# A change to a kernel

A Trainium2 kernel in raw Bass. Each change is traced through the code before it is run; then its result is given, and at the end why.

## The inputs

From the reference program:

~~~python
kernel_name = 'mk_adj_preln_d2_adj_r2_b6a19b'
~~~

The reference program's inputs, by name, type and shape:

~~~text
x: float32 [64, 128, 384]
adj: float32 [64, 128, 128]
L0_gnn_Wq: float32 [384, 384]
L0_gnn_Wk: float32 [384, 384]
L0_gnn_Wv: float32 [384, 384]
L0_gnn_bv: float32 [384]
L0_gnn_Wo: float32 [384, 384]
L0_gnn_bo: float32 [384]
L1_gnn_W_left: float32 [2, 384, 384]
L1_gnn_W_right: float32 [2, 384, 384]
L1_gnn_W_lin: float32 [2, 384, 384]
L1_gnn_b_lin: float32 [2, 384]
L1_gnn_ln_a: float32 [2, 384]
L1_gnn_ln_b: float32 [2, 384]
~~~

## The kernel

This version passes the check below. Parts that the changes do not touch are left out, as marked.

~~~python
from contextlib import ExitStack
import concourse.bass as bass
from concourse import mybir
ALU = mybir.AluOpType
ACT = mybir.ActivationFunctionType
F32 = mybir.dt.float32
F32R = mybir.dt.float32r
F16 = mybir.dt.float16
I32 = mybir.dt.int32
P = 128
H = 384
C = H // P
G = 2
T = G * P
NH = 12
D = H // NH
HC = P // D
DA = D + 1
HL = H + 2
L = 2
HI, LO = 0, 1
LN_EPS = 1e-5
GNN_EPS = 1e-3
SUM_EPS = 1e-10
# ... lines 25 to 31 stand in the diff
def w_right(l):
    return 5 + 3 * l
# ... lines 34 to 61 stand in the diff
    assert x_d.shape[1] == P and x_d.shape[2] == H and NG % 2 == 0
    with ExitStack() as ctx:
        def sb(name, shape, dt=F32):
# ... lines 65 to 76 stand in the diff
        lower = sb("lower", [P, P])
        bias_rows = sb("bias_rows", [P, H], F32R)
        pick = sb("pick", [P, 3, P], F32R)
        bo_all = sb("bo_all", [P, H])
        lna_all = sb("lna_all", [P, H])
        lnb_all = sb("lnb_all", [P, H])
        lna_col = sb("lna_col", [P, C])
        lnb_col = sb("lnb_col", [P, C])
        x_sb = sb("x_sb", [P, 2, G, H])
        adj_sb = sb("adj_sb", [P, 2, G, P])
# ... lines 87 to 89 left out
        q3 = sb("q3", [3 * D, NH, T], F16)
        k3 = sb("k3", [3 * D, NH, T], F16)
        v2 = sb("v2", [P, 2, G, NH, DA], F16)
        prob = sb("prob", [P, G, NH, P])
        pT = sb("pT", [P, 2, NH, P], F16)
        o_sb = sb("o_sb", [P, G, H])
        oT = sb("oT", [P, 2, C, P], F32R)
        x1 = sb("x1", [P, 2, G, H])
        rmax = sb("rmax", [P, G, NH])
        nmax = sb("nmax", [P, G, NH])
        row0 = sb("row0", [P, G, NH])
        rinv = sb("rinv", [P, G, NH])
# ... lines 102 to 104 left out
        hl = sb("hl", [P, 2, G, HL], F32R)
# ... lines 106 to 109 left out
        dT = sb("dT", [P, 2, G, P], F32R)
        c_sb = sb("c_sb", [P, G, H])
        mask = sb("mask", [P, G, 2, P])
        adjT = sb("adjT", [P, G, P])
        stats = {k: sb(f"stats_{k}", [P, G, 6]) for k in ("ln1", "ln2", "gnn")}
        mv = {k: sb(f"mv_{k}", [P, G, 2]) for k in ("ln1", "ln2", "gnn")}
        newton = {k: sb(f"newton_{k}", [P, 3, G]) for k in ("ln1", "ln2", "gnn")}
        inv = {k: sb(f"inv_{k}", [P, G]) for k in ("ln1", "ln2", "gnn")}
# ... lines 118 to 137 stand in the diff
        s_out = [sem("out0"), sem("out1")]
        hx_pick = work[:, 0:3 * P].rearrange("p (b q) -> p b q", b=3)
        ones_zeros = work[:, 3 * P:3 * P + 4 * G].rearrange("p (s g k) -> p s g k", s=2, g=G)
        def ge(eng, s, value):
# ... lines 142 to 175 stand in the diff
                    k = offset + ahead
                    if isinstance(first, int):
                        if 0 <= first + k < NG:
# ... lines 179 to 203 stand in the diff
                sp.dma_start(prob[:, m % 2, 0:C * C, :].rearrange("p (c a) b -> p c (a b)", c=C),
                             w_d[m].rearrange("(c p) o -> p c o", p=P)).then_inc(s_wload[m % 2], 16)
            def stack(dst, s, first, parts):
                for a in range(HC):
                    for r, part in enumerate(parts):
# ... lines 209 to 216 stand in the diff
                elif step == "a_qk2":
                    wait_drained(sp, "QK2", g)
                    stack(k3, s_k3, C, (HI, HI, LO))
                elif step == "b_ln1":
                    ge(sp, s_y, g + 1)
                    sp.dma_start(out_d[bass.ds(g * G, G), :, :].rearrange("g p h -> p g h"), x1[:, p, :, :]).then_inc(s_out[p], 16)
            walk(sp, run)
            for p in range(2):
                sp.wait_ge(s_out[p], 16 * (NG // 2))
        STACKED = 16 * 3 * HC
        @block.tensor
        def _(pe):
            def split_mm(out, pairs, first=True, last=True):
                n = 0
                for lhsT, rhs in pairs:
                    mm = pe.matmul(out, lhsT, rhs, start=(first and n == 0), stop=(last and n == len(pairs) - 1))
                    n += 1
                return mm
            def transposes(job, g, src, chunks):
                wait_bank(pe, job, g)
                for n, c in enumerate(chunks):
# ... lines 238 to 251 stand in the diff
                split_mm(bank(job)[:, 0:H], pairs).then_inc(full(job), 1)
            def run(step, g, p, n):
                if step == "a_t1":
                    ge(pe, s_xn1, g + 1)
                    transposes("T1a", g, xn1, (0, 1))
                    transposes("T1b", g, xn1, (2,))
                elif step[:4] == "a_qk":
                    k = int(step[4])
# ... lines 260 to 286 stand in the diff
                    ge(pe, s_exp, G * C * g + j * C + c + 1)
                    wait_bank(pe, job, g)
                    for a in range(HC):
                        mm = pe.transpose(bank(job)[:, a * P:(a + 1) * P], prob[:, j, c * HC + a, :], ident[:, :])
                    mm.then_inc(full(job), 1)
                elif step[:4] == "a_pv":
                    j = int(step[4])
                    job = f"PV{j}"
                    if j == 0:
                        wait_drained(pe, "V0", g)
                        wait_drained(pe, "V1", g)
# ... lines 298 to 300 left out
                    for h in range(NH):
                        for n, (a, b) in enumerate(PARTS):
                            mm = pe.matmul(bank(job)[:, h * DA:(h + 1) * DA], pT[:, a, h, :], v2[:, b, j, h, :],
                                           start=(h == 0 and n == 0), stop=(n == 2), skip_group_check=True)
                    mm.then_inc(full(job), 1)
                elif step[:4] == "a_ot":
                    j = int(step[4])
                    job = f"OT{j}"
                    wait_drained(pe, f"PV{j}", g)
                    wait_bank(pe, job, g)
                    for c in range(C):
                        mm = pe.transpose(bank(job)[:, c * P:(c + 1) * P], o_sb[:, j, c * P:(c + 1) * P], ident[:, :])
                    mm.then_inc(full(job), 1)
# ... lines 314 to 321 left out
                elif step == "b_at":
                    ge(pe, s_adjin[p], 16 * (n + 1))
                    wait_bank(pe, "AT", g)
                    for j in range(G):
                        mm = pe.transpose(bank("AT")[:, j * P:(j + 1) * P], adj_sb[:, p, j, :], ident[:, :])
                    mm.then_inc(full("AT"), 1)
                elif step[:3] == "b_n":
                    l, k = int(step[3]), int(step[4])
                    if k == 0 and l == 0:
                        wait_drained(pe, "T2a", g)
                        wait_drained(pe, "T2b", g)
                    if k == 0 and l == 1:
                        ge(pe, s_h1lo, g + 1)
                    outs = [(m(l), c) for m in (w_left, w_right) for c in range(C)][2 * k:2 * k + 2]
# ... lines 336 to 339 left out
                elif step[:3] == "b_u":
# ... lines 341 to 344 left out
                    wait_bank(pe, job, g)
                    for j in range(G):
                        tok = slice(j * P, (j + 1) * P)
                        mm = split_mm(bank(job)[:, j * 2 * P:(j + 1) * 2 * P],
# ... lines 349 to 361 stand in the diff
                    transposes("HTb", g, c_sb, (2,))
            pe.wait_ge(s_gconst, 1)
            walk(pe, run)
        @block.scalar
        def _(act):
            for m in range(NW):
                act.wait_ge(s_wload[m % 2], 16 * (m // 2 + 1))
# ... lines 369 to 382 stand in the diff
                    for j in range(G):
                        z = act.activation(xn1[:, j, :], x_sb[:, p, j, :], ACT.Relu, bias=shift["ln1"][:, j:j + 1], scale=inv["ln1"][:, j:j + 1])
                    z.then_inc(s_xn1, 1)
                elif step == "a_t1":
                    hi("T1a", g, hA[:, HI, 0:2, :], 2 * T, "p (c t) -> p c t", c=2)
                    hi("T1b", g, hA[:, HI, 2, :], T)
                elif step[:4] == "a_qk":
                    k = int(step[4])
                    hi(f"QK{k}", g, qk[:, HI, 2 * k:2 * k + 2, :], 2 * T, "p (c t) -> p c t", c=2)
                elif step[:3] == "a_v":
# ... lines 393 to 403 stand in the diff
                elif step[:4] == "a_ot":
# ... lines 405 to 410 stand in the diff
                    z.then_inc(s_xn2, 1)
                elif step == "a_t2":
                    hi("T2a", g, h0[:, HI, 0:2, :], 2 * T, "p (c t) -> p c t", c=2)
                    hi("T2b", g, h0[:, HI, 2, :], T)
                elif step == "b_at":
                    hi("AT", g, adjT[:, :, :], T, "p (g i) -> p g i", g=G)
# ... lines 417 to 420 left out
                elif step[:4] == "b_hl":
                    l, j = int(step[4]), int(step[5])
                    hi(f"HL{l}{j}", g, hl[:, HI, j, 0:H], H)
                elif step[:3] == "b_u":
                    l = int(step[3])
                    ge(act, s_w, L * g + l + 1)
                    act.activation(wu, wu, ACT.Exp, scale=1 / TEMPER).then_inc(s_e, 1)
# ... lines 428 to 441 stand in the diff
                    z.then_inc(s_z, 1)
                elif step == "b_ht":
                    for job, chunks in (("HTa", (0, 1)), ("HTb", (2,))):
                        wait_filled(act, job, g)
                        for n, c in enumerate(chunks):
                            r = act.activation(hx[:, c, :], bank(job)[:, n * T:(n + 1) * T], ACT.Relu, bias=lnb_col[:, c:c + 1], scale=lna_col[:, c:c + 1])
                        r.then_inc(free(job), 1)
            walk(act, run)
        @block.vector
        def _(dve):
            for m in range(NW):
                dve.wait_ge(s_whi, m + 1)
                dve.scalar_tensor_tensor(out=W[:, m, LO, :, :], in0=prob[:, m % 2, 0:C * C, :].rearrange("p (c a) b -> p c (a b)", c=C),
                                         scalar={WQ: Q_SCALE, WK: K_SCALE}.get(m, 1.0), in1=W[:, m, HI, :, :].bitcast(F32),
# ... lines 456 to 515 stand in the diff
                elif step[:4] == "a_qk":
                    k = int(step[4])
                    lo(f"QK{k}", g, qk[:, LO, 2 * k:2 * k + 2, :], qk[:, HI, 2 * k:2 * k + 2, :], 2 * T, "p (c t) -> p c t", c=2)
                elif step[:3] == "a_v":
# ... lines 520 to 539 stand in the diff
                    lo(f"P{j}{c}", g, pT[:, LO, hs, :], pT[:, HI, hs, :], HC * P, "p (h q) -> p h q", h=HC)
                elif step[:4] == "a_pv":
# ... lines 542 to 554 stand in the diff
                elif step[:4] == "a_ot":
                    j = int(step[4])
                    lo(f"OT{j}", g, oT[:, LO, :, :], oT[:, HI, :, :], H, "p (c q) -> p c q", c=C)
                elif step[:4] == "a_wo":
                    j = int(step[4])
                    job = f"WO{j}"
                    if j == 0:
                        ge(dve, s_xbo, g + 1)
                        ge(dve, s_out[p], 16 * n)
                    wait_filled(dve, job, g)
                    dve.tensor_tensor(x1[:, p, j, :], bank(job)[:, 0:H], x_sb[:, p, j, :], ALU.add).then_inc(free(job), 1)
# ... lines 566 to 572 stand in the diff
                elif step == "b_at":
                    wait_hi(dve, "AT", g)
                    dve.tensor_tensor(mask[:, :, 0, :], bank("AT")[:, 0:T].rearrange("p (g i) -> p g i", g=G),
                                      upper[:, :].unsqueeze(1).to_broadcast([P, G, P]), ALU.mult).then_inc(free("AT"), 1)
# ... lines 577 to 580 left out
                elif step[:4] == "b_hl":
                    l, j = int(step[4]), int(step[5])
                    lo(f"HL{l}{j}", g, hl[:, LO, j, 0:H], hl[:, HI, j, 0:H], H)
                elif step[:3] == "b_u":
                    l = int(step[3])
                    job = f"U{l}"
                    if l == 0:
                        wait_drained(dve, "AT", g)
                        ge(dve, s_mr, g + 1)
# ... lines 590 to 605 stand in the diff
                        dve.scalar_tensor_tensor(out=x1[:, p, :, :], in0=flat, scalar=0.0, in1=x1[:, p, :, :],
                                                 op0=ALU.max, op1=ALU.add).then_inc(s_y, 1)
                elif step == "b_ht":
# ... lines 609 to 625 stand in the diff
            pool.memset(upper[:, :], 1.0).then_inc(s_setup, 1)
            pool.memset(lower[:, :], 1.0).then_inc(s_setup, 1)
            pool.wait_ge(s_setup, 3)
# ... lines 629 to 634 left out
            pool.memset(v2[:, HI, :, :, D:DA], 1.0).then_inc(s_setup, 1)
            pool.memset(v2[:, LO, :, :, D:DA], 0.0).then_inc(s_setup, 1)
            pool.memset(ones_zeros, 0.0).then_inc(s_setup, 1)
# ... lines 638 to 643 stand in the diff
            for dst, src in ((bo_all[:, :], bo_d), (lna_all[:, :], lna_d[1]), (lnb_all[:, :], lnb_d[1])):
                pool.dma_start(dst, src.unsqueeze(0).to_broadcast([P, H])).then_inc(s_cload, 16)
            for dst, src in ((lna_col, lna_d[0]), (lnb_col, lnb_d[0])):
                for c in range(C):
                    pool.dma_start(dst[:, c:c + 1], src[c * P:(c + 1) * P].rearrange("(p a) -> p a", a=1)).then_inc(s_cload, 16)
# ... lines 649 to 656 left out
            def run(step, g, p, n):
                if step == "a_t1":
                    ge(pool, s_xn1, g + 1)
                    pool.tensor_tensor(x_sb[:, p, :, :], x_sb[:, p, :, :], bo_all[:, :].unsqueeze(1).to_broadcast([P, G, H]), ALU.add).then_inc(s_xbo, 1)
                elif step == "b_at":
                    wait_drained(pool, "AT", g)
                    if not (isinstance(g, int) and g == 0):
                        wait_drained(pool, "U1", g - 1)
                    pool.tensor_tensor(mask[:, :, 1, :], adj_sb[:, p, :, :], lower[:, :].unsqueeze(1).to_broadcast([P, G, P]), ALU.mult).then_inc(s_mr, 1)
                elif step[:3] == "b_u":
                    l = int(step[3])
                    wait_drained(pool, f"U{l}", g)
                    pool.tensor_tensor(wu, tu[:, :, 0, :], tu[:, :, 1, :], ALU.add).then_inc(s_w, 1)
                    ge(pool, s_e, L * g + l + 1)
                    pool.tensor_tensor(wu, wu, adjT[:, :, :], ALU.mult).then_inc(s_d, 1)
                    ge(pool, s_dhi, L * g + l + 1)
                    pool.tensor_tensor(dT[:, LO, :, :], wu, dT[:, HI, :, :].bitcast(F32), ALU.subtract).then_inc(s_dlo, 1)
                elif step == "b_ht":
                    ge(pool, s_h1hi, g + 1)
                    pool.tensor_tensor(h1[:, LO, :, :], hx, h1[:, HI, :, :].bitcast(F32), ALU.subtract).then_inc(s_h1lo, 1)
                elif step == "b_ln1":
                    ge(pool, s_z, L * g + 2)
                    pool.tensor_tensor(c_sb[:, :, :], c_sb[:, :, :], lna_all[:, :].unsqueeze(1).to_broadcast([P, G, H]), ALU.mult).then_inc(s_za, 1)
                    ge(pool, s_za, g + 1)
                    pool.tensor_tensor(c_sb[:, :, :], c_sb[:, :, :], lnb_all[:, :].unsqueeze(1).to_broadcast([P, G, H]), ALU.add).then_inc(s_zb, 1)
# ... lines 682 to 703 left out
~~~

## The check

Each version is built for the chip and then run in the instruction-level simulator with its race detector on. The run must end, and the outputs must be finite and agree with the reference within bounds. A version can fail by a data race, a semaphore race, a deadlock, NaN or inf, wrong values, a read of memory that it has not written, or a refusal by the build. The simulator fills memory that was never written with NaN and refuses most reads of bytes that still belong to an earlier tile.

## Change 1, to the kernel above

~~~diff
--- before.py
+++ after.py
@@ -25,7 +25,7 @@
 Q_SCALE = H ** -0.5 / 2 * 8
 K_SCALE = 1 / 8
 TEMPER = H ** 0.5
-RSQRT_MAGIC = 1597463007.0
+TINY = 1e-30
 WQ, WK, WV, WO = range(4)
 def w_left(l):
     return 4 + 3 * l
@@ -34,28 +34,26 @@
 def w_lin(l):
     return 6 + 3 * l
 NW = 4 + 3 * L
-A_JOBS = ["T1a", "T1b", "QK0", "QK1", "QK2", "V0", "V1", "S00", "S01", "S02", "S10", "S11", "S12",
-          "P00", "P01", "P02", "PV0", "OT0", "WO0", "P10", "P11", "P12", "PV1", "OT1", "WO1",
-          "T2a", "T2b"]
-B_JOBS = ["AT", "N00", "N01", "N02", "HL00", "HL01", "U0", "C00", "C01", "HTa", "HTb",
-          "N10", "N11", "N12", "HL10", "HL11", "U1", "C10", "C11"]
-A_BANKS = 5
-B_BANKS = 3
-A_HI = [j for j in A_JOBS if j[0] != "S" and j[:2] not in ("PV", "WO")]
-B_HI = [j for j in B_JOBS if j[0] in "NA" or j[:2] == "HL"]
+RINGS = {
+    "a_head": (3, ["T1a", "T1b", "QK0", "QK1", "QK2", "V0", "V1", "S00", "S01", "S02", "S10", "S11", "S12"]),
+    "a_tail": (3, ["P00", "P01", "P02", "PV0", "OT0", "P10", "P11", "P12", "WO0", "PV1", "OT1", "WO1", "T2a", "T2b"]),
+    "b": (2, ["AT", "N00", "N01", "N02", "U0", "HL00", "HL01", "C00", "C01", "HTa", "HTb",
+              "N10", "N11", "N12", "U1", "HL10", "HL11", "C10", "C11"]),
+}
+HI_JOBS = {
+    "a_head": ["T1a", "T1b", "QK0", "QK1", "QK2", "V0", "V1"],
+    "a_tail": ["P00", "P01", "P02", "OT0", "P10", "P11", "P12", "OT1", "T2a", "T2b"],
+    "b": ["AT", "N00", "N01", "N02", "HL00", "HL01", "N10", "N11", "N12", "HL10", "HL11"],
+}
 ORDER = [
-    ("a_ln1", 1), ("b_at", 0), ("b_n00", 0), ("b_n01", 0), ("a_t1", 1), ("b_n02", 0),
-    ("a_qk0", 1), ("b_hl00", 0), ("a_qk1", 1), ("b_hl01", 0), ("a_qk2", 1), ("b_u0", 0),
-    ("a_v0", 1), ("a_v1", 1), ("b_c00", 0), ("b_c01", 0), ("b_ln0", 0),
-    ("a_s00", 1), ("a_s01", 1), ("a_s02", 1), ("b_ht", 0), ("a_s10", 1), ("a_s11", 1), ("a_s12", 1),
-    ("a_p00", 1), ("a_p01", 1), ("a_p02", 1), ("a_pv0", 1), ("b_n10", 0), ("a_ot0", 1),
-    ("b_n11", 0), ("a_wo0", 1), ("a_p10", 1), ("a_p11", 1), ("a_p12", 1), ("b_n12", 0),
-    ("a_pv1", 1), ("b_hl10", 0), ("a_ot1", 1), ("b_hl11", 0), ("a_wo1", 1), ("b_u1", 0),
-    ("a_ln2", 1), ("b_c10", 0), ("b_c11", 0), ("b_ln1", 0), ("a_t2", 1),
+    ("b_at", 0), ("ld_adj", 2), ("b_n00", 0), ("a_p00", 1), ("a_p01", 1), ("a_p02", 1), ("b_n01", 0), ("a_pv0", 1),
+    ("b_n02", 0), ("a_ot0", 1), ("b_u0", 0), ("a_p10", 1), ("a_p11", 1), ("a_p12", 1), ("a_wo0", 1),
+    ("b_hl00", 0), ("a_pv1", 1), ("b_hl01", 0), ("a_ln1", 2), ("b_c0", 0), ("b_ln0", 0),
+    ("a_ot1", 1), ("a_t1", 2), ("a_wo1", 1), ("ld_x", 3), ("a_qk0", 2), ("a_ln2", 1), ("a_qk1", 2), ("a_qk2", 2), ("b_ht", 0),
+    ("a_v0", 2), ("a_t2", 1), ("a_v1", 2), ("b_n10", 0), ("b_n11", 0), ("b_n12", 0), ("b_u1", 0),
+    ("a_s0", 2), ("b_hl10", 0), ("a_s1", 2), ("b_hl11", 0), ("b_c1", 0), ("b_ln1", 0),
 ]
 CONST_LOADS = 2 + 3 + 2 * C
-LINKS_A = 2 * (2 + 2 + 9 + 1) + 4 * G
-LINKS_B = L * (2 + 2 + 9 + 3) + L * G
 AHEAD = max(ahead for _, ahead in ORDER)
 def build(nc, x_d, adj_d, w_d, bias_d, bo_d, lna_d, lnb_d, out_d):
     NG = x_d.shape[0] // G
@@ -65,12 +63,10 @@
             return ctx.enter_context(nc.sbuf_tensor(name, shape, dt))
         def sem(name):
             return ctx.enter_context(nc.semaphore(name))
-        banks_a = [ctx.enter_context(nc.psum_tensor(f"bank_a{i}", [P, 512], F32)) for i in range(A_BANKS)]
-        banks_b = [ctx.enter_context(nc.psum_tensor(f"bank_b{i}", [P, 512], F32)) for i in range(B_BANKS)]
-        full_a = [sem(f"full_a{i}") for i in range(A_BANKS)]
-        free_a = [sem(f"free_a{i}") for i in range(A_BANKS)]
-        full_b = [sem(f"full_b{i}") for i in range(B_BANKS)]
-        free_b = [sem(f"free_b{i}") for i in range(B_BANKS)]
+        banks = {r: [ctx.enter_context(nc.psum_tensor(f"bank_{r}{i}", [P, 512], F32)) for i in range(n)] for r, (n, _) in RINGS.items()}
+        full_sems = {r: [sem(f"full_{r}{i}") for i in range(n)] for r, (n, _) in RINGS.items()}
+        free_sems = {r: [sem(f"free_{r}{i}") for i in range(n)] for r, (n, _) in RINGS.items()}
+        hi_sems = {r: sem(f"hi_{r}") for r in RINGS}
         W = sb("weights", [P, NW, 2, C, H], F32R)
         ident = sb("ident", [P, P])
         upper = sb("upper", [P, P])
@@ -118,20 +114,24 @@
         shift = {k: sb(f"shift_{k}", [P, G]) for k in ("ln1", "ln2", "gnn")}
         sums = sb("sums", [P, G])
         rsum = sb("rsum", [P, G])
-        carrier = sb("carrier", [P, 1])
+        eps_cols = sb("eps_cols", [P, 2])
+        eps_col = {LN_EPS: eps_cols[:, 0:1], TINY: eps_cols[:, 1:2]}
+        carrier = sb("carrier", [P, 3 + G * C])
         s_wload = [sem("wload0"), sem("wload1")]
         s_setup = sem("setup")
+        s_setup_dve = sem("setup_vector")
         s_carrier = sem("carrier")
+        s_eps = sem("eps")
         s_whi, s_wlo, s_const, s_cload, s_gconst = (sem(n) for n in ("w_hi", "w_lo", "consts", "const_load", "gp_consts"))
         s_xin = [sem("x_in0"), sem("x_in1")]
         s_adjin = [sem("adj_in0"), sem("adj_in1")]
-        s_chain_a = sem("vector_chain_a")
         s_ln1, s_xn1, s_ln2, s_xn2, s_xbo = (sem(n) for n in ("ln1_stats", "xn1", "ln2_stats", "xn2", "x_plus_bo"))
-        s_hi_a = sem("hi_a")
         s_q3, s_k3 = sem("q3_in"), sem("k3_in")
         s_max, s_exp = sem("row_max"), sem("exps")
-        s_chain_b = sem("vector_chain_b")
-        s_hi_b = sem("hi_b")
+        chain = {k: sem(f"chain_{k}") for k in ("ln1", "ln2", "gnn", "pv", "sum")}
+        s_var = {k: sem(f"var_{k}") for k in ("ln1", "ln2", "gnn")}
+        s_ln = {k: sem(f"log_{k}") for k in ("ln1", "ln2", "gnn")}
+        s_guess = {k: sem(f"guess_{k}") for k in ("ln1", "ln2", "gnn")}
         s_mr, s_w, s_e, s_d, s_dhi, s_dlo = (sem(n) for n in ("mask_right", "u_sum", "exp_u", "delta", "delta_hi", "delta_lo"))
         s_rsum, s_lnb, s_z, s_h1hi, s_h1lo = (sem(n) for n in ("row_sum_inv", "gnn_stats", "normed", "h1_hi", "h1_lo"))
         s_za, s_zb, s_y = sem("scaled"), sem("shifted"), sem("result")
@@ -142,34 +142,34 @@
             if isinstance(value, int) and value <= 0:
                 return
             eng.wait_ge(s, value)
-        def ring(job, stage):
-            jobs, n = (A_JOBS, A_BANKS) if stage == "a" else (B_JOBS, B_BANKS)
-            at = jobs.index(job)
-            uses = len(range(at % n, len(jobs), n))
-            return at % n, at // n, uses
-        def stage_of(job):
-            return "a" if job in A_JOBS else "b"
+        def ring(job):
+            for r, (n, jobs) in RINGS.items():
+                if job in jobs:
+                    at = jobs.index(job)
+                    return r, at % n, at // n, len(range(at % n, len(jobs), n))
         def bank(job):
-            s = stage_of(job)
-            return (banks_a if s == "a" else banks_b)[ring(job, s)[0]]
+            r, at, _, _ = ring(job)
+            return banks[r][at]
         def full(job):
-            s = stage_of(job)
-            return (full_a if s == "a" else full_b)[ring(job, s)[0]]
+            r, at, _, _ = ring(job)
+            return full_sems[r][at]
         def free(job):
-            s = stage_of(job)
-            return (free_a if s == "a" else free_b)[ring(job, s)[0]]
+            r, at, _, _ = ring(job)
+            return free_sems[r][at]
         def wait_filled(eng, job, g):
-            _, at, uses = ring(job, stage_of(job))
-            ge(eng, full(job), uses * g + at + 1)
+            _, _, before, uses = ring(job)
+            ge(eng, full(job), uses * g + before + 1)
         def wait_drained(eng, job, g):
-            _, at, uses = ring(job, stage_of(job))
-            ge(eng, free(job), uses * g + at + 1)
+            _, _, before, uses = ring(job)
+            ge(eng, free(job), uses * g + before + 1)
         def wait_bank(eng, job, g):
-            _, at, uses = ring(job, stage_of(job))
-            ge(eng, free(job), uses * g + at)
+            _, _, before, uses = ring(job)
+            ge(eng, free(job), uses * g + before)
+        def hi_sem(job):
+            return hi_sems[ring(job)[0]]
         def wait_hi(eng, job, g):
-            jobs, s = (A_HI, s_hi_a) if stage_of(job) == "a" else (B_HI, s_hi_b)
-            ge(eng, s, len(jobs) * g + jobs.index(job) + 1)
+            jobs = HI_JOBS[ring(job)[0]]
+            ge(eng, hi_sem(job), len(jobs) * g + jobs.index(job) + 1)
         def walk(eng, run):
             def half(first, offset):
                 for step, ahead in ORDER:
@@ -179,25 +179,19 @@
                             run(step, first + k, (first + k) % 2, (first + k) // 2)
                     else:
                         run(step, first * 2 + k, k % 2, first + k // 2)
-            for h in range(-AHEAD, 2):
+            first = 1
+            last = (NG - AHEAD) // 2
+            for h in range(-AHEAD, 2 * first):
                 half(h, 0)
-            with eng.Fori(1, NG // 2 - 1) as pair:
+            with eng.Fori(first, last) as pair:
                 half(pair, 0)
                 half(pair, 1)
-            for h in range(NG - 2, NG):
+            for h in range(2 * last, NG):
                 half(h, 0)
         PARTS = [(HI, HI), (HI, LO), (LO, HI)]
         block = ctx.enter_context(nc.Block())
         @block.sync
         def _(sp):
-            def load(g, p):
-                if isinstance(g, int) and g >= NG:
-                    return
-                wait_drained(sp, "WO1", g - 2)
-                sp.dma_start(x_sb[:, p, :, :], x_d[bass.ds(g * G, G), :, :].rearrange("g p h -> p g h")).then_inc(s_xin[p], 16)
-                ge(sp, s_mr, g - 1)
-                sp.dma_start(adj_sb[:, p, :, :], adj_d[bass.ds(g * G, G), :, :].rearrange("g p h -> p g h")).then_inc(s_adjin[p], 16)
-            load(0, 0)
             for m in range(NW):
                 if m >= 2:
                     sp.wait_ge(s_wlo, m - 1)
@@ -209,8 +203,12 @@
                         sp.dma_start(dst[D * r:D * r + D, a:NH:HC, :],
                                      qk[D * a:D * a + D, part, first:first + C, :]).then_inc(s, 16)
             def run(step, g, p, n):
-                if step == "a_ln1":
-                    load(g + 1, 1 - p)
+                if step == "ld_x":
+                    wait_drained(sp, "WO1", g - 2)
+                    sp.dma_start(x_sb[:, p, :, :], x_d[bass.ds(g * G, G), :, :].rearrange("g p h -> p g h")).then_inc(s_xin[p], 16)
+                elif step == "ld_adj":
+                    ge(sp, s_mr, g - 1)
+                    sp.dma_start(adj_sb[:, p, :, :], adj_d[bass.ds(g * G, G), :, :].rearrange("g p h -> p g h")).then_inc(s_adjin[p], 16)
                 elif step == "a_qk1":
                     wait_drained(sp, "QK1", g)
                     stack(q3, s_q3, 0, (HI, LO, HI))
@@ -238,14 +236,19 @@
                     for j in range(G):
                         mm = pe.transpose(bank(job)[:, n * T + j * P:n * T + (j + 1) * P], src[:, j, c * P:(c + 1) * P], ident[:, :])
                 mm.then_inc(full(job), 1)
+            def need(m, g):
+                if isinstance(g, int) and g == 0:
+                    pe.wait_ge(s_wlo, m + 1)
             def project(job, g, outs, h):
                 wait_bank(pe, job, g)
+                need(max(m for m, _ in outs), g)
                 for n, (m, o) in enumerate(outs):
                     mm = split_mm(bank(job)[:, n * T:(n + 1) * T],
                                   [(W[:, m, a, c, o * P:(o + 1) * P], h[:, b, c, :]) for c in range(C) for a, b in PARTS])
                 mm.then_inc(full(job), 1)
             def rows(job, g, m, h, j, bias=None):
                 wait_bank(pe, job, g)
+                need(m, g)
                 pairs = [(h[:, a, c, j * P:(j + 1) * P], W[:, m, b, c, :]) for c in range(C) for a, b in PARTS]
                 if bias is not None:
                     pairs.append((pick[:, bias, :], bias_rows[:, :]))
@@ -260,27 +263,25 @@
                     if k == 0:
                         wait_drained(pe, "T1a", g)
                         wait_drained(pe, "T1b", g)
-                    if k == 0 and isinstance(g, int) and g == 0:
-                        pe.wait_ge(s_wlo, WK + 1)
                     outs = [(WQ, 0), (WQ, 1), (WQ, 2), (WK, 0), (WK, 1), (WK, 2)][2 * k:2 * k + 2]
                     project(f"QK{k}", g, outs, hA)
                 elif step[:3] == "a_v":
                     j = int(step[3])
                     if isinstance(g, int) and g == 0:
-                        pe.wait_ge(s_wlo, NW)
                         pe.wait_ge(s_const, 1)
                     rows(f"V{j}", g, WV, hA, j, bias=0)
                 elif step[:3] == "a_s":
-                    j, c = int(step[3]), int(step[4])
-                    job = f"S{j}{c}"
-                    if j == 0 and c == 0:
+                    j = int(step[3])
+                    if j == 0:
                         ge(pe, s_q3, STACKED * (g + 1))
                         ge(pe, s_k3, STACKED * (g + 1))
-                    wait_bank(pe, job, g)
-                    for a in range(HC):
-                        h = c * HC + a
-                        mm = pe.matmul(bank(job)[:, a * P:(a + 1) * P], q3[:, h, j * P:(j + 1) * P], k3[:, h, j * P:(j + 1) * P], start=True, stop=True)
-                    mm.then_inc(full(job), 1)
+                    for c in range(C):
+                        job = f"S{j}{c}"
+                        wait_bank(pe, job, g)
+                        for a in range(HC):
+                            h = c * HC + a
+                            mm = pe.matmul(bank(job)[:, a * P:(a + 1) * P], q3[:, h, j * P:(j + 1) * P], k3[:, h, j * P:(j + 1) * P], start=True, stop=True)
+                        mm.then_inc(full(job), 1)
                 elif step[:3] == "a_p" and step[3] != "v":
                     j, c = int(step[3]), int(step[4])
                     job = f"P{j}{c}"
@@ -349,13 +350,13 @@
                                       [(h[:, a, c, tok], n2[:, b, :, c, tok]) for c in range(C) for a, b in PARTS])
                     mm.then_inc(full(job), 1)
                 elif step[:3] == "b_c":
-                    l, j = int(step[3]), int(step[4])
-                    job = f"C{l}{j}"
-                    if j == 0:
-                        ge(pe, s_dlo, L * g + l + 1)
-                    wait_drained(pe, f"HL{l}{j}", g)
-                    wait_bank(pe, job, g)
-                    split_mm(bank(job)[:, 0:HL], [(dT[:, a, j, :], hl[:, b, j, :]) for a, b in PARTS]).then_inc(full(job), 1)
+                    l = int(step[3])
+                    ge(pe, s_dlo, L * g + l + 1)
+                    for j in range(G):
+                        job = f"C{l}{j}"
+                        wait_drained(pe, f"HL{l}{j}", g)
+                        wait_bank(pe, job, g)
+                        split_mm(bank(job)[:, 0:HL], [(dT[:, a, j, :], hl[:, b, j, :]) for a, b in PARTS]).then_inc(full(job), 1)
                 elif step == "b_ht":
                     ge(pe, s_z, L * g + 1)
                     transposes("HTa", g, c_sb, (0, 1))
@@ -369,14 +370,21 @@
                 act.activation(W[:, m, HI, :, :], prob[:, m % 2, 0:C * C, :].rearrange("p (c a) b -> p c (a b)", c=C), ACT.Copy,
                                scale={WQ: Q_SCALE, WK: K_SCALE}.get(m, 1.0)).then_inc(s_whi, 1)
             act.wait_ge(s_cload, 16 * CONST_LOADS)
+            act.wait_ge(s_eps, 2)
             def hi(job, grp, out, cols, pattern=None, **kw):
                 wait_filled(act, job, grp)
                 src = bank(job)[:, 0:cols]
                 if pattern:
                     src = src.rearrange(pattern, **kw)
-                act.activation(out, src, ACT.Copy).then_inc(s_hi_a if stage_of(job) == "a" else s_hi_b, 1)
+                act.activation(out, src, ACT.Copy).then_inc(hi_sem(job), 1)
+            def guess(k, g, scale, eps, turn=0, turns=1):
+                ge(act, s_var[k], turns * g + turn + 1)
+                act.activation(newton[k][:, 0, :], mv[k][:, :, 1], ACT.Ln, bias=eps_col[eps], scale=scale).then_inc(s_ln[k], 1)
+                ge(act, s_ln[k], turns * g + turn + 1)
+                act.activation(newton[k][:, 1, :], newton[k][:, 0, :], ACT.Exp, scale=-0.5).then_inc(s_guess[k], 1)
             def run(step, g, p, n):
                 if step == "a_ln1":
+                    guess("ln1", g, 1.0, LN_EPS)
                     ge(act, s_ln1, g + 1)
                     ge(act, s_q3, STACKED * g)
                     ge(act, s_k3, STACKED * g)
@@ -393,11 +401,12 @@
                     j = int(step[3])
                     hi(f"V{j}", g, v2[:, HI, j, :, 0:D], H, "p (h d) -> p h d", h=NH)
                 elif step[:3] == "a_s":
-                    j, c = int(step[3]), int(step[4])
-                    ge(act, s_max, G * C * g + j * C + c + 1)
-                    for h in range(c * HC, (c + 1) * HC):
-                        e = act.activation(prob[:, j, h, :], prob[:, j, h, :], ACT.Exp, bias=nmax[:, j, h:h + 1], scale=2.0)
-                    e.then_inc(s_exp, 1)
+                    j = int(step[3])
+                    for c in range(C):
+                        ge(act, s_max, G * C * g + j * C + c + 1)
+                        for h in range(c * HC, (c + 1) * HC):
+                            e = act.activation(prob[:, j, h, :], prob[:, j, h, :], ACT.Exp, bias=nmax[:, j, h:h + 1], scale=2.0)
+                        e.then_inc(s_exp, 1)
                 elif step[:3] == "a_p" and step[3] != "v":
                     j, c = int(step[3]), int(step[4])
                     hi(f"P{j}{c}", g, pT[:, HI, c * HC:(c + 1) * HC, :], HC * P, "p (h q) -> p h q", h=HC)
@@ -405,6 +414,7 @@
                     j = int(step[4])
                     hi(f"OT{j}", g, oT[:, HI, :, :], H, "p (c q) -> p c q", c=C)
                 elif step == "a_ln2":
+                    guess("ln2", g, 1.0, LN_EPS)
                     ge(act, s_ln2, g + 1)
                     for j in range(G):
                         z = act.activation(o_sb[:, j, :], x1[:, p, j, :], ACT.Relu, bias=shift["ln2"][:, j:j + 1], scale=inv["ln2"][:, j:j + 1])
@@ -428,14 +438,16 @@
                     ge(act, s_d, L * g + l + 1)
                     act.activation(dT[:, HI, :, :], wu, ACT.Copy).then_inc(s_dhi, 1)
                 elif step[:3] == "b_c":
-                    l, j = int(step[3]), int(step[4])
-                    job = f"C{l}{j}"
-                    ge(act, s_rsum, L * G * g + G * l + j + 1)
+                    l = int(step[3])
                     if l == 0:
                         ge(act, s_y, g)
-                    act.activation(c_sb[:, j, :], bank(job)[:, 0:H], ACT.Copy, scale=rsum[:, j:j + 1]).then_inc(free(job), 1)
+                    ge(act, s_rsum, L * g + l + 1)
+                    for j in range(G):
+                        job = f"C{l}{j}"
+                        act.activation(c_sb[:, j, :], bank(job)[:, 0:H], ACT.Copy, scale=rsum[:, j:j + 1]).then_inc(free(job), 1)
                 elif step[:4] == "b_ln":
                     l = int(step[4])
+                    guess("gnn", g, H / (H - 1), TINY, turn=l, turns=L)
                     ge(act, s_lnb, L * g + l + 1)
                     for j in range(G):
                         z = act.activation(c_sb[:, j, :], c_sb[:, j, :], ACT.Identity, bias=shift["gnn"][:, j:j + 1], scale=inv["gnn"][:, j:j + 1])
@@ -456,60 +468,53 @@
                                          op0=ALU.mult, op1=ALU.subtract).then_inc(s_wlo, 1)
             dve.wait_ge(s_cload, 16 * CONST_LOADS)
             dve.wait_ge(s_gconst, 2)
-            dve.tensor_copy(bias_rows[:, :], o_sb[:, 0, :]).then_inc(s_chain_a, 1)
-            dve.wait_ge(s_chain_a, 1)
-            dve.tensor_tensor(o_sb[32:64, 1, :], o_sb[32:64, 0, :], bias_rows[32:64, :].bitcast(F32), ALU.subtract).then_inc(s_chain_a, 1)
-            dve.wait_ge(s_chain_a, 2)
-            dve.tensor_copy(bias_rows[32:64, :], o_sb[32:64, 1, :]).then_inc(s_chain_a, 1)
-            dve.tensor_copy(pick[:, :, :], hx_pick).then_inc(s_chain_a, 1)
-            dve.tensor_copy(hl[:, :, :, H:HL], ones_zeros).then_inc(s_chain_a, 1)
-            dve.wait_ge(s_chain_a, 5)
+            dve.tensor_copy(bias_rows[:, :], o_sb[:, 0, :]).then_inc(s_setup_dve, 1)
+            dve.wait_ge(s_setup_dve, 1)
+            dve.tensor_tensor(o_sb[32:64, 1, :], o_sb[32:64, 0, :], bias_rows[32:64, :].bitcast(F32), ALU.subtract).then_inc(s_setup_dve, 1)
+            dve.wait_ge(s_setup_dve, 2)
+            dve.tensor_copy(bias_rows[32:64, :], o_sb[32:64, 1, :]).then_inc(s_setup_dve, 1)
+            dve.tensor_copy(pick[:, :, :], hx_pick).then_inc(s_setup_dve, 1)
+            dve.tensor_copy(hl[:, :, :, H:HL], ones_zeros).then_inc(s_setup_dve, 1)
+            dve.wait_ge(s_setup_dve, 5)
             dve.engine_nop().then_inc(s_const, 1)
-            SETUP_LINKS = 5
-            links = {"a": [0, LINKS_A, SETUP_LINKS, s_chain_a], "b": [0, LINKS_B, 0, s_chain_b]}
-            def link(ins, stage, g):
-                k = links[stage]
-                k[0] += 1
-                ins.then_inc(k[3], 1)
-                dve.wait_ge(k[3], k[1] * g + k[0] + k[2])
-            def take_wait():
-                dve.memset(carrier[:, :], 0.0).then_inc(s_carrier, 1)
+            place = {}
+            def link(ins, k, g, count):
+                place[k] = place.get(k, 0) % count + 1
+                ins.then_inc(chain[k], 1)
+                dve.wait_ge(chain[k], count * g + place[k])
+            def take_wait(at):
+                dve.memset(carrier[:, at:at + 1], 0.0).then_inc(s_carrier, 1)
             def lo(job, grp, out, hi_part, cols, pattern=None, **kw):
                 wait_hi(dve, job, grp)
                 src = bank(job)[:, 0:cols]
                 if pattern:
                     src = src.rearrange(pattern, **kw)
                 dve.tensor_tensor(out, src, hi_part if hi_part.dtype == F16 else hi_part.bitcast(F32), ALU.subtract).then_inc(free(job), 1)
-            def norm_scales(k, g, stage, src, ddof_eps, done):
+            def mean_var(k, g, src, links):
                 for j in range(G):
                     st = dve.bn_stats(stats[k][:, j, :], src(j))
-                link(st, stage, g)
-                take_wait()
+                link(st, k, g, links)
+                take_wait(("ln1", "ln2", "gnn").index(k))
                 for j in range(G):
                     ag = dve.bn_aggr(mv[k][:, j, :], stats[k][:, j, :])
-                link(ag, stage, g)
-                v, y, t = newton[k][:, 0, :], newton[k][:, 1, :], newton[k][:, 2, :]
-                var, mean = mv[k][:, :, 1], mv[k][:, :, 0]
-                if ddof_eps is None:
-                    link(dve.tensor_scalar(v, var, LN_EPS, None, ALU.add), stage, g)
-                else:
-                    link(dve.tensor_scalar(v, var, H / (H - 1), None, ALU.mult), stage, g)
-                link(dve.tensor_scalar(y.bitcast(I32), v.bitcast(I32), -0.5, RSQRT_MAGIC, ALU.mult, ALU.add), stage, g)
-                for _ in range(3):
-                    link(dve.tensor_tensor(t, y, y, ALU.mult), stage, g)
-                    link(dve.scalar_tensor_tensor(out=t, in0=t, scalar=-0.5, in1=v, op0=ALU.mult, op1=ALU.mult), stage, g)
-                    link(dve.scalar_tensor_tensor(out=y, in0=t, scalar=1.5, in1=y, op0=ALU.add, op1=ALU.mult), stage, g)
-                if ddof_eps is None:
-                    link(dve.tensor_copy(inv[k][:, :], y), stage, g)
-                else:
-                    link(dve.tensor_tensor(t, y, v, ALU.mult), stage, g)
-                    link(dve.tensor_scalar(t, t, ddof_eps, None, ALU.add), stage, g)
-                    link(dve.reciprocal(inv[k][:, :], t), stage, g)
-                dve.scalar_tensor_tensor(out=shift[k][:, :], in0=mean, scalar=-1.0, in1=inv[k][:, :], op0=ALU.mult, op1=ALU.mult).then_inc(done, 1)
+                ag.then_inc(s_var[k], 1)
+            def refine(k, g, op, value, links):
+                y, t, var = newton[k][:, 1, :], newton[k][:, 2, :], mv[k][:, :, 1]
+                link(dve.scalar_tensor_tensor(out=t, in0=y, scalar=-0.5, in1=y, op0=ALU.mult, op1=ALU.mult), k, g, links)
+                link(dve.scalar_tensor_tensor(out=t, in0=var, scalar=value, in1=t, op0=op, op1=ALU.mult), k, g, links)
+                link(dve.scalar_tensor_tensor(out=inv[k][:, :], in0=t, scalar=1.5, in1=y, op0=ALU.add, op1=ALU.mult), k, g, links)
+            def shifted(k, done):
+                dve.scalar_tensor_tensor(out=shift[k][:, :], in0=mv[k][:, :, 0], scalar=-1.0, in1=inv[k][:, :],
+                                         op0=ALU.mult, op1=ALU.mult).then_inc(done, 1)
+            LN_LINKS = 1 + 3
+            GNN_LINKS = L * (1 + 3 + 3)
             def run(step, g, p, n):
                 if step == "a_ln1":
                     ge(dve, s_xin[p], 16 * (n + 1))
-                    norm_scales("ln1", g, "a", lambda j: x_sb[:, p, j, :], None, s_ln1)
+                    mean_var("ln1", g, lambda j: x_sb[:, p, j, :], LN_LINKS)
+                    ge(dve, s_guess["ln1"], g + 1)
+                    refine("ln1", g, ALU.add, LN_EPS, LN_LINKS)
+                    shifted("ln1", s_ln1)
                 elif step == "a_t1":
                     lo("T1a", g, hA[:, LO, 0:2, :], hA[:, HI, 0:2, :], 2 * T, "p (c t) -> p c t", c=2)
                     lo("T1b", g, hA[:, LO, 2, :], hA[:, HI, 2, :], T)
@@ -520,20 +525,25 @@
                     j = int(step[3])
                     lo(f"V{j}", g, v2[:, LO, j, :, 0:D], v2[:, HI, j, :, 0:D], H, "p (h d) -> p h d", h=NH)
                 elif step[:3] == "a_s":
-                    j, c = int(step[3]), int(step[4])
-                    job = f"S{j}{c}"
-                    if j == 0 and c == 0:
+                    j = int(step[3])
+                    if j == 0:
                         ge(dve, s_adjin[p], 16 * (n + 1))
-                    wait_filled(dve, job, g)
-                    take_wait()
-                    for a in range(HC):
-                        h = c * HC + a
-                        r = dve.tensor_tensor_reduce(prob[:, j, h, :], bank(job)[:, a * P:(a + 1) * P], adj_sb[:, p, j, :],
-                                                     1.0, -3.0e38, ALU.add, ALU.max, rmax[:, j, h:h + 1])
-                    r.then_inc(free(job), 1)
-                    wait_drained(dve, job, g)
-                    hs = slice(c * HC, (c + 1) * HC)
-                    dve.tensor_scalar(nmax[:, j, hs], rmax[:, j, hs], -2.0, None, ALU.mult).then_inc(s_max, 1)
+                    def negate(c):
+                        wait_drained(dve, f"S{j}{c}", g)
+                        hs = slice(c * HC, (c + 1) * HC)
+                        dve.tensor_scalar(nmax[:, j, hs], rmax[:, j, hs], -2.0, None, ALU.mult).then_inc(s_max, 1)
+                    for c in range(C):
+                        job = f"S{j}{c}"
+                        wait_filled(dve, job, g)
+                        take_wait(3 + j * C + c)
+                        for a in range(HC):
+                            h = c * HC + a
+                            r = dve.tensor_tensor_reduce(prob[:, j, h, :], bank(job)[:, a * P:(a + 1) * P], adj_sb[:, p, j, :],
+                                                         1.0, -3.0e38, ALU.add, ALU.max, rmax[:, j, h:h + 1])
+                        r.then_inc(free(job), 1)
+                        if c:
+                            negate(c - 1)
+                    negate(C - 1)
                 elif step[:3] == "a_p" and step[3] != "v":
                     j, c = int(step[3]), int(step[4])
                     hs = slice(c * HC, (c + 1) * HC)
@@ -542,13 +552,13 @@
                     j = int(step[4])
                     job = f"PV{j}"
                     pv = bank(job)[:, 0:NH * DA].rearrange("p (h d) -> p h d", d=DA)
-                    link(dve.tensor_scalar(row0[:, j, :], rmax[:, j, :], 0.0, None, ALU.is_equal), "a", g)
+                    link(dve.tensor_scalar(row0[:, j, :], rmax[:, j, :], 0.0, None, ALU.is_equal), "pv", g, G * 3)
                     wait_filled(dve, job, g)
-                    link(dve.scalar_tensor_tensor(out=row0[:, j, :], in0=pv[:, :, D], scalar=float(P), in1=row0[:, j, :],
-                                                  op0=ALU.is_equal, op1=ALU.mult), "a", g)
-                    link(dve.reciprocal(rinv[:, j, :], pv[:, :, D]), "a", g)
+                    dve.scalar_tensor_tensor(out=row0[:, j, :], in0=pv[:, :, D], scalar=float(P), in1=row0[:, j, :],
+                                             op0=ALU.is_equal, op1=ALU.mult)
+                    link(dve.reciprocal(rinv[:, j, :], pv[:, :, D]), "pv", g, G * 3)
                     link(dve.scalar_tensor_tensor(out=rinv[:, j, :], in0=row0[:, j, :], scalar=-1.0, in1=rinv[:, j, :],
-                                                  op0=ALU.add, op1=ALU.mult), "a", g)
+                                                  op0=ALU.add, op1=ALU.mult), "pv", g, G * 3)
                     dve.scalar_tensor_tensor(out=o_sb[:, j, :].rearrange("p (h d) -> p h d", h=NH), in0=pv[:, :, 0:D], scalar=-1.0,
                                              in1=rinv[:, j, :].unsqueeze(2).to_broadcast([P, NH, D]),
                                              op0=ALU.mult, op1=ALU.mult).then_inc(free(job), 1)
@@ -566,7 +576,10 @@
                 elif step == "a_ln2":
                     wait_drained(dve, "WO0", g)
                     wait_drained(dve, "WO1", g)
-                    norm_scales("ln2", g, "a", lambda j: x1[:, p, j, :], None, s_ln2)
+                    mean_var("ln2", g, lambda j: x1[:, p, j, :], LN_LINKS)
+                    ge(dve, s_guess["ln2"], g + 1)
+                    refine("ln2", g, ALU.add, LN_EPS, LN_LINKS)
+                    shifted("ln2", s_ln2)
                 elif step == "a_t2":
                     lo("T2a", g, h0[:, LO, 0:2, :], h0[:, HI, 0:2, :], 2 * T, "p (c t) -> p c t", c=2)
                     lo("T2b", g, h0[:, LO, 2, :], h0[:, HI, 2, :], T)
@@ -590,16 +603,25 @@
                     wait_filled(dve, job, g)
                     dve.tensor_tensor(tu, bank(job)[:, :].rearrange("p (g s i) -> p g s i", g=G, s=2), mask[:, :, :, :], ALU.mult).then_inc(free(job), 1)
                 elif step[:3] == "b_c":
-                    l, j = int(step[3]), int(step[4])
-                    job = f"C{l}{j}"
-                    wait_filled(dve, job, g)
-                    link(dve.tensor_scalar(sums[:, j:j + 1], bank(job)[:, H:H + 1], SUM_EPS, None, ALU.add), "b", g)
-                    dve.reciprocal(rsum[:, j:j + 1], sums[:, j:j + 1]).then_inc(s_rsum, 1)
+                    l = int(step[3])
+                    for j in range(G):
+                        wait_filled(dve, f"C{l}{j}", g)
+                        q = dve.tensor_scalar(sums[:, j:j + 1], bank(f"C{l}{j}")[:, H:H + 1], SUM_EPS, None, ALU.add)
+                    link(q, "sum", g, L)
+                    dve.reciprocal(rsum[:, :], sums[:, :]).then_inc(s_rsum, 1)
                 elif step[:4] == "b_ln":
                     l = int(step[4])
                     for j in range(G):
                         wait_drained(dve, f"C{l}{j}", g)
-                    norm_scales("gnn", g, "b", lambda j: c_sb[:, j, :], GNN_EPS, s_lnb)
+                    mean_var("gnn", g, lambda j: c_sb[:, j, :], GNN_LINKS)
+                    ge(dve, s_guess["gnn"], L * g + l + 1)
+                    refine("gnn", g, ALU.mult, H / (H - 1), GNN_LINKS)
+                    t = newton["gnn"][:, 2, :]
+                    link(dve.scalar_tensor_tensor(out=t, in0=mv["gnn"][:, :, 1], scalar=H / (H - 1), in1=inv["gnn"][:, :],
+                                                  op0=ALU.mult, op1=ALU.mult), "gnn", g, GNN_LINKS)
+                    link(dve.tensor_scalar(t, t, GNN_EPS, None, ALU.add), "gnn", g, GNN_LINKS)
+                    link(dve.reciprocal(inv["gnn"][:, :], t), "gnn", g, GNN_LINKS)
+                    shifted("gnn", s_lnb)
                     if l == 1:
                         ge(dve, s_zb, g + 1)
                         flat = c_sb[:, :, :]
@@ -609,17 +631,7 @@
                     wait_drained(dve, "HTa", g)
                     wait_drained(dve, "HTb", g)
                     dve.tensor_copy(h1[:, HI, :, :], hx).then_inc(s_h1hi, 1)
-            def walk_run(step, g, p, n):
-                if step == "a_ln1":
-                    links["a"][0] = 0
-                if step == "b_at":
-                    links["b"][0] = 0
-                run(step, g, p, n)
-                if step == "a_t2":
-                    assert links["a"][0] == LINKS_A, links
-                if step == "b_ln1":
-                    assert links["b"][0] == LINKS_B, links
-            walk(dve, walk_run)
+            walk(dve, run)
         @block.gpsimd
         def _(pool):
             pool.memset(ident[:, :], 0.0).then_inc(s_setup, 1)
@@ -638,6 +650,8 @@
             pool.memset(hx_pick, 0.0).then_inc(s_setup, 1)
             pool.memset(o_sb[:, 0, :], 0.0).then_inc(s_setup, 1)
             pool.wait_ge(s_setup, 10)
+            for eps, col in eps_col.items():
+                pool.memset(col, eps).then_inc(s_eps, 1)
             pool.memset(ones_zeros[:, HI, :, 0:1], 1.0).then_inc(s_setup, 1)
             for r in (0, 32):
                 pool.dma_start(o_sb[r:r + 3, 0, :], bias_d).then_inc(s_cload, 16)
~~~

### Trace

1. Hunks in diff order, without judgement.
   - Constants: `RSQRT_MAGIC` goes, `TINY` comes. The two job lists become `RINGS` (3+3+2 banks) and `HI_JOBS`. `ORDER` is new, with a lead of up to 3.
   - Banks and semaphores are kept per ring. `eps_cols` [P,2] is new, `carrier` grows to [P,9], and there are new `s_setup_dve`, `s_eps`, `chain`, `s_var`, `s_ln`, `s_guess`.
   - `walk` has new bounds. SP loads become steps `ld_x` and `ld_adj`.
   - PE: `need` is added; `a_s` and `b_c` are merged over c and j.
   - ACT: `guess` (Ln, then Exp), merged `a_s` and `b_c`.
   - DVE: `mean_var`, `refine`, `shifted`, per-purpose links, delayed `negate`, and one unlinked PV op.
   - Pool: two memsets into `eps_col`.

2. Walk bounds. AHEAD = 3, so the prologue runs h = -3..1. The loop runs pair = 1..last-1, with last = (NG-3)//2 = (NG-4)/2 for even NG. Its largest group is 2(last-1)+1+3 = 2·last+2 = NG-2, in range. The epilogue covers h = NG-4..NG-1, with `0 <= first + k < NG` as guard. Each step meets each group once.

3. Do ring lists agree with PE order? The a_tail steps run p00,p01,p02,pv0,ot0,p10,p11,p12,wo0,pv1,ot1,wo1,t2, which is the list. The b steps run at,n00..n02,u0,hl00,hl01,c0,ht,n10..n12,u1,hl10,hl11,c1, also the list. a_head matches too. Uses per slot: a_head 5,4,4; a_tail 5,5,4; b 10,9. Each `HI_JOBS` list is the ACT order of its ring. Eight banks in all: PSUM is exactly filled.

4. Does merged `b_c` wait on itself? C00 is b index 7, slot 1, and waits for free >= 9g+3, met by N00, N02, HL00. C01 is index 8, slot 0, and waits for 10g+4, met by AT, N01, U0, HL01. Both fill without a C drain. DVE then reads both H columns, and `link(q, "sum", g, L)` precedes the reciprocal. ACT waits `s_rsum` at L*g+l+1 before it touches either bank, so DVE and ACT do not meet there. HTa (slot 1) waits for ACT's drain of C00. Closed.

5. SP order. `ld_x` for g waits WO1 of g-2: WO1 is index 11, slot 2, value 4(g-2)+4. For g=0,1 this is -4 and 0, skipped. For g=2 it is 4, met by `a_wo1` of group 0, which stands before `ld_x` in half -1. `ld_adj` for g waits `s_mr` >= g-1, met by `b_at` of g-2 in the same half just before. That Pool op follows AT's drain on DVE, itself later than DVE's `a_s` of g-2, so every reader of `adj_sb[p]` is finished. Two loads on one `s_xin[p]` are never in flight together, because WO1 of g-2 follows its own load.

6. The weight loads now precede `ld_x` of group 0. They need only DVE's split loop, which waits on no x load. Is WO read too early now that V no longer waits for `NW`? The WO lines are left out. PE passes `wait_drained(pe, "T1a", g)` before QK0, and DVE drains T1a only after its whole weight loop, so all `W` LO parts are complete by then, and `s_whi` waits in the loop cover the HI parts. Closed by DVE's program order.

7. Overlap of head g+2 with tail g+1. `prob`: PE transposes P of h+1; DVE's P12 `lo` waits on `wait_hi`, which follows the transposes, and DVE writes `prob` in `a_s0` of h+2 only afterwards. `v2`: ACT writes V0 of h+2 after full(V0), which PE issues after PV1 of h+1, and MATMULs complete in program order by the Trainium skill's TensorE page. `rmax` is read in `a_pv` before `a_s` on the same engine, and DVE waits for that read's link. `q3`/`k3`: the stack waits for QK1/QK2 drained, and PE ran S of the previous group before those.

8. `h0` is written by T2 of h+1 now in mid-half. PE reads `h0` of h for N0, U0 and HL0, all before T2; ACT waits for full(T2a). `x1[p]`: WO0 of h+1 waits `s_out[p]` at 16n, the output of h-1 from the preceding half. `o_sb`: OT1 is read before `a_ln2` writes, through the WO drains and `s_ln2`. `xn1` is defined in left-out lines, so whether it shares bytes with another buffer cannot be settled; the printed waits on `s_q3` and `s_k3` before its write stay.

9. U before HL. `dT` HI of layer l is written after PE's previous C, since U stands behind it in PE order. Pool's `wu` is finished before C through `s_dlo`, and HT's write of `hx` follows `s_z`. No ring wait points forward.

10. `guess`. DVE increments `s_var` on the last bn_aggr; ACT waits, writes newton row 0, waits `s_ln`, writes row 1, increments `s_guess`. DVE waits `s_guess` before `refine`. Could the next round overwrite row 1 while DVE reads it? The next `s_var` follows this round's refine on DVE. Could `inv` be rewritten under ACT's normalising op? The next `s_guess` comes after that op on ACT, whose queue is strict FIFO. Turns for gnn: 2g+1 and 2g+2 match L*g+l+1.

11. Who writes the bias columns? Pool's `memset(col, eps)` increments `s_eps` twice; ACT waits for 2 before the walk. Pool's preceding wait depends on its own setup. The [P,1] bias and immediate scale are legal.

12. Arithmetic: t = -0.5y², times (var+eps) or (var·H/(H-1)), inv = (t+1.5)y: one Newton step from a close guess. The Trainium skill's ScalarE page measures exp at up to 165 ULP; one step squares that error. For var = 0 in gnn, y ≈ 1e15 and y² ≈ 1e30 are finite, t = 0, std = 0, and `GNN_EPS` gives inv = 1000. No NaN.

13. Link counts. ln: 1+3 = 4. gnn: per layer 1+3+3 = 7, twice 14. pv: 3 per j, 6. sum: 2. `place` returns to 1 at each new group. The unlinked `row0` op is followed by the reciprocal, whose link is awaited before `row0` is read. The Trainium skill's VectorE page says one intervening DVE op or a semaphore removes the stale read; here both are present.

14. `a_s`: `negate(c-1)` waits free of S(j,c-1), already incremented by DVE. ACT's `s_max` values stay 6g+3j+c+1. S10 reuses slot 1 of S00, drained by reductions that do not wait for S10. `take_wait` reaches column 3+3+2 = 8 of 9. SBUF growth is 40 bytes per partition, and the left-out buffers prevent a total.

15. Weighing. No printed line yields a cycle, an unguarded overwrite or an unwritten read. The riskiest new access is DVE's read of `newton[k][:, 1, :]`, closed by `ge(dve, s_guess[k], ...)`. Remaining doubt is aliasing in the left-out lines under the new overlap. The forecast is a pass.

Verdict before the run: it passes the check (chance of passing: 82 in 100).

### Result

The version passed the check.

## Why change 1 passed

A near version deadlocked:

~~~text
DeadlockException: Deadlock detected!
simulate(): machine quiescent with 31 timeline(s) still parked — deadlock:
  core 0 I-101: parked on SemWait { wait: SyncWait { sync_type: semaphore, id: 113, ant_name: Some("free_a_tail2"), wait_mode: sem_ge_imm, wait_value: Some(4), wait_reg: None }, receive_overhead_ns: 0 }
  core 0 I-4868: parked on SemWait { wait: SyncWait { sync_type: semaphore, id: 105, ant_name: Some("full_a_tail2"), wait_mode: sem_ge_imm, wait_value: Some(3), wait_reg: None }, receive_overhead_ns: 8 }
[cut]
~~~

From that version to this one:

~~~diff
--- before.py
+++ after.py
@@ -37,5 +37,5 @@
 RINGS = {
     "a_head": (3, ["T1a", "T1b", "QK0", "QK1", "QK2", "V0", "V1", "S00", "S01", "S02", "S10", "S11", "S12"]),
-    "a_tail": (3, ["P00", "P01", "P02", "PV0", "OT0", "WO0", "P10", "P11", "P12", "PV1", "OT1", "WO1", "T2a", "T2b"]),
+    "a_tail": (3, ["P00", "P01", "P02", "PV0", "OT0", "P10", "P11", "P12", "WO0", "PV1", "OT1", "WO1", "T2a", "T2b"]),
     "b": (2, ["AT", "N00", "N01", "N02", "U0", "HL00", "HL01", "C00", "C01", "HTa", "HTb",
               "N10", "N11", "N12", "U1", "HL10", "HL11", "C10", "C11"]),
~~~

The passing version holds because each ring's job list follows the order in which the PE program issues those jobs. The easiest place to break this was `a_tail`: `ORDER` puts `a_p10`, `a_p11` and `a_p12` before `a_wo0`, and the list has `"OT0", "P10", "P11", "P12", "WO0"`. P12 is index 7, slot 1, and needs only OT0 drained. WO0 is index 8, slot 2, and needs P10 drained. Both were issued earlier.

The near version listed WO0 before P10 with the same code otherwise. WO0 was then index 5 and P12 index 8, both in slot 2. For group 0, `wait_bank` made P12 wait for `free_a_tail2` at 2, which needs WO0 drained, while WO0 stands behind P12 in the PE program.

The message fits. `full_a_tail2` at 3 is the value of `wait_filled` for P12 of group 0. `free_a_tail2` at 4 is the value that SP's `ld_x` for group 2 waits for, WO1 of group 0 drained. The PE wait at 2 is likely among the cut lines. The rule comes from the code: `ring` counts a slot's reuse by list position, and PE takes waits in program order.

The trace in hindsight. The forecast was right. Step 3 decided it: it set the `a_tail` steps against the list, which is the place where the near version broke. Step 5's value of 4 for WO1 of group 0 is the value in the message. The last step named the read of `newton[k][:, 1, :]` as riskiest, while the near run points to the ring order. Steps 6, 8 and 14 touched left-out lines: the WO product, the definition of `xn1`, and the buffers needed for an SBUF total. The pass settles those doubts for the build and simulator only; the chip was not run.

To carry over. When a change reorders steps or job lists that share a ring of PSUM banks, lay each list beside the PE issue order and check that every job's previous user of the slot is issued and drained without needing a later PE step.
